# ScalarE instruction order in the lead-in turns: placement of the token-scorer evacuation relative to the layer-norm, delta and key work

A Trainium2 kernel in raw Bass, reviewed for correctness before it was run.

## The reference

~~~python
import numpy as np
import jax
import jax.numpy as jnp
def _softmax(x, axis=-1):
    return jax.nn.softmax(x, axis=axis)
def _gelu(x):
    return jax.nn.gelu(x, approximate=True)
def _silu(x):
    return jax.nn.silu(x)
def _sigmoid(x):
    return jax.nn.sigmoid(x)
def _layernorm(x, axis=-1, eps=1e-05):
    m = jnp.mean(x, axis=axis, keepdims=True)
    v = jnp.var(x, axis=axis, keepdims=True)
    return (x - m) / jnp.sqrt(v + eps)
def _scatter_add(tgt, idx, src, axis=0):
    return tgt.at[idx].add(src)
def _segment_sum(src, seg, n):
    return jax.ops.segment_sum(src, seg, n)
kernel_name = 'mk_vit_tower_d1_tok_img1024_r4_361add'
def setup_inputs(seed: int=0):
    np.random.seed(seed)
    _w = jnp.asarray
    def _rec_inputs():
        import jax
        import jax.numpy as jnp
        _rk = jax.random.key(seed)
        x = -7.10856e-05 + 0.999911 * jax.random.normal(jax.random.fold_in(_rk, 1), (16, 1, 1024, 256), jnp.float32)
        return x
    x = _rec_inputs()
    def _L0_tok_setup():
        import jax, jax.numpy as jnp
        import numpy as np
        B, T, X, D, H = (16, 1, 1024, 256, 128)
        key = jax.random.key(seed)
        k0, k1, k2 = jax.random.split(key, 3)
        s1 = 1.0 / np.sqrt(D)
        s2 = 1.0 / np.sqrt(H)
        return {'encoder_outputs': jax.random.normal(k0, (B, T, X, D), dtype=jnp.float32), 'W1': jax.random.uniform(k1, (D, H), minval=-s1, maxval=s1, dtype=jnp.float32), 'b1': jnp.zeros((H,), dtype=jnp.float32), 'W2': jax.random.uniform(k2, (H, 1), minval=-s2, maxval=s2, dtype=jnp.float32), 'b2': jnp.zeros((1,), dtype=jnp.float32)}
    _L0_tok_all = _L0_tok_setup()
    _L0_tok_in = {k: v for k, v in _L0_tok_all.items() if k in ('W1', 'b1', 'W2', 'b2')}
    del _L0_tok_all
    def _L0_attn_setup():
        import jax, jax.numpy as jnp
        import numpy as np
        T, B, D = (512, 8, 256)
        N_STATE, BLK = (256, 8)
        NB = N_STATE // BLK
        def _reference_tuple_inner(x, W_k, W_v, W_q):
            Tn, Bn, Dn = x.shape
            xf = x.reshape(Tn * Bn, Dn)
            k = (xf @ W_k.T).reshape(Tn, Bn, NB, BLK)
            v = (xf @ W_v.T).reshape(Tn, Bn, NB, BLK)
            q = (xf @ W_q.T).reshape(Tn, Bn, NB, BLK)
            S0 = jnp.zeros((Bn, NB, BLK, BLK), dtype=x.dtype)
            def step(S, kvq):
                k_t, v_t, q_t = kvq
                k_norm = k_t / (jnp.linalg.norm(k_t, axis=-1, keepdims=True) + 1e-06)
                retrieved = jnp.einsum('bnij,bnj->bni', S, k_norm)
                delta = v_t - retrieved
                S_new = jnp.tanh(S + jnp.einsum('bni,bnj->bnij', delta, k_norm))
                Sq = jnp.einsum('bnij,bnj->bni', S_new, q_t).reshape(Bn, NB * BLK)
                out = Sq * jax.nn.silu(Sq)
                return (S_new, out)
            S_final, outputs = jax.lax.scan(step, S0, (k, v, q))
            return (outputs, S_final)
        key = jax.random.key(seed)
        k1, k2, k3, k4 = jax.random.split(key, 4)
        scale = float(np.sqrt(2.0 / (N_STATE + D)))
        return {'x': jax.random.normal(k1, (T, B, D), dtype=jnp.float32), 'W_k': jax.random.normal(k2, (N_STATE, D), dtype=jnp.float32) * scale, 'W_v': jax.random.normal(k3, (N_STATE, D), dtype=jnp.float32) * scale, 'W_q': jax.random.normal(k4, (N_STATE, D), dtype=jnp.float32) * scale}
    _L0_attn_all = _L0_attn_setup()
    _L0_attn_in = {k: v for k, v in _L0_attn_all.items() if k in ('W_k', 'W_v', 'W_q')}
    del _L0_attn_all
    def _L0_ffn_setup():
        import jax, jax.numpy as jnp
        import numpy as np
        NUM_GEMMS = 8
        HIDDEN = 256
        INTER = 1024
        key = jax.random.key(seed)
        k_x, k_w1, k_b1, k_w2, k_b2 = jax.random.split(key, 5)
        x = jax.random.normal(k_x, (8, 512, HIDDEN), dtype=jnp.float32)
        s1 = 1.0 / np.sqrt(HIDDEN)
        s2 = 1.0 / np.sqrt(INTER)
        W1 = jax.random.uniform(k_w1, (NUM_GEMMS, INTER, HIDDEN), jnp.float32, -s1, s1)
        b1 = jax.random.uniform(k_b1, (NUM_GEMMS, INTER), jnp.float32, -s1, s1)
        W2 = jax.random.uniform(k_w2, (NUM_GEMMS, HIDDEN, INTER), jnp.float32, -s2, s2)
        b2 = jax.random.uniform(k_b2, (NUM_GEMMS, HIDDEN), jnp.float32, -s2, s2)
        return {'x': x, 'W1': W1, 'b1': b1, 'W2': W2, 'b2': b2}
    _L0_ffn_all = _L0_ffn_setup()
    _L0_ffn_in = {k: v for k, v in _L0_ffn_all.items() if k in ('W1', 'b1', 'W2', 'b2')}
    del _L0_ffn_all
    return {'x': x, 'L0_tok_W1': _L0_tok_in['W1'], 'L0_tok_b1': _L0_tok_in['b1'], 'L0_tok_W2': _L0_tok_in['W2'], 'L0_tok_b2': _L0_tok_in['b2'], 'L0_attn_W_k': _L0_attn_in['W_k'], 'L0_attn_W_v': _L0_attn_in['W_v'], 'L0_attn_W_q': _L0_attn_in['W_q'], 'L0_ffn_W1': _L0_ffn_in['W1'], 'L0_ffn_b1': _L0_ffn_in['b1'], 'L0_ffn_W2': _L0_ffn_in['W2'], 'L0_ffn_b2': _L0_ffn_in['b2']}
def reference(x, L0_tok_W1, L0_tok_b1, L0_tok_W2, L0_tok_b2, L0_attn_W_k, L0_attn_W_v, L0_attn_W_q, L0_ffn_W1, L0_ffn_b1, L0_ffn_W2, L0_ffn_b2):
    import jax
    import jax.numpy as jnp
    def _L0_tok_ref(encoder_outputs, W1, b1, W2, b2):
        import jax, jax.numpy as jnp
        import numpy as np
        B, T, X, D, H = (16, 1, 1024, 256, 128)
        h = jnp.tanh(encoder_outputs @ W1 + b1)
        energy = h @ W2 + b2
        energy = jnp.transpose(energy, (0, 3, 2, 1))
        weights = jax.nn.softmax(jnp.squeeze(energy, -1), axis=1)
        out = (encoder_outputs * weights[..., None]).sum(axis=1)
        return out
    def _L0_attn_ref(x, W_k, W_v, W_q):
        import jax, jax.numpy as jnp
        import numpy as np
        T, B, D = (512, 8, 256)
        N_STATE, BLK = (256, 8)
        NB = N_STATE // BLK
        def _reference_tuple_inner(x, W_k, W_v, W_q):
            Tn, Bn, Dn = x.shape
            xf = x.reshape(Tn * Bn, Dn)
            k = (xf @ W_k.T).reshape(Tn, Bn, NB, BLK)
            v = (xf @ W_v.T).reshape(Tn, Bn, NB, BLK)
            q = (xf @ W_q.T).reshape(Tn, Bn, NB, BLK)
            S0 = jnp.zeros((Bn, NB, BLK, BLK), dtype=x.dtype)
            def step(S, kvq):
                k_t, v_t, q_t = kvq
                k_norm = k_t / (jnp.linalg.norm(k_t, axis=-1, keepdims=True) + 1e-06)
                retrieved = jnp.einsum('bnij,bnj->bni', S, k_norm)
                delta = v_t - retrieved
                S_new = jnp.tanh(S + jnp.einsum('bni,bnj->bnij', delta, k_norm))
                Sq = jnp.einsum('bnij,bnj->bni', S_new, q_t).reshape(Bn, NB * BLK)
                out = Sq * jax.nn.silu(Sq)
                return (S_new, out)
            S_final, outputs = jax.lax.scan(step, S0, (k, v, q))
            return (outputs, S_final)
        return _reference_tuple_inner(x, W_k, W_v, W_q)[0]
    def _L0_ffn_ref(x, W1, b1, W2, b2):
        import jax, jax.numpy as jnp
        import numpy as np
        NUM_GEMMS = 8
        HIDDEN = 256
        INTER = 1024
        orig_shape = x.shape
        token_num = int(np.prod(orig_shape[:-1]))
        m = token_num // NUM_GEMMS
        xg = x.reshape(NUM_GEMMS, m, HIDDEN)
        h1 = jnp.einsum('gmh,goh->gmo', xg, W1) + b1[:, None, :]
        h2 = jnp.einsum('gmo,gho->gmh', h1, W2) + b2[:, None, :]
        return h2.reshape(orig_shape)
    h = _L0_tok_ref(x, L0_tok_W1, L0_tok_b1, L0_tok_W2, L0_tok_b2)
    h = h + _L0_attn_ref(_layernorm(h, axis=-1), L0_attn_W_k, L0_attn_W_v, L0_attn_W_q)
    h = h + _L0_ffn_ref(_layernorm(h, axis=-1), L0_ffn_W1, L0_ffn_b1, L0_ffn_W2, L0_ffn_b2)
    return h
_drawn_inputs = setup_inputs
def setup_inputs(seed=0):
    import zlib
    import numpy as np
    out = dict(_drawn_inputs(seed))
    spreads = {'L0_tok_b1': (0.0, 0.1)}
    factors = {'L0_ffn_b1': 5.905, 'L0_ffn_b2': 6.78}
    for name, (base, spread) in spreads.items():
        noise = np.random.default_rng([zlib.crc32(name.encode()), seed]).standard_normal(out[name].shape)
        drawn = base * np.exp(spread * noise) if base else spread * noise
        out[name] = jnp.asarray(drawn.astype(out[name].dtype))
    for name, factor in factors.items():
        out[name] = (out[name] * factor).astype(out[name].dtype)
    return out
~~~

## The kernel before

This version passed the check below.

~~~python
import concourse.bass as bass
from concourse import mybir
from contextlib import ExitStack
STEPS, BATCH, DIM = 16, 1024, 256
HIDDEN = 128
BLOCKS, BLK = 32, 8
GROUPS, INTER = 8, 1024
LN_EPS, NORM_EPS = 1e-5, 1e-6
P = 128
KT = DIM // P
SLOTS = STEPS * BATCH // P
LANES = BATCH // P
PER_GROUP = SLOTS // GROUPS
QUAD = 4
PLANE = BLOCKS * BLK
STATE = BLK * PLANE
HALF = STATE // 2
OT = INTER // P
L_XT = 25
L_TOK = 23
L_XW = 14
L_SOFT = 17
L_LN1 = 11
L_KEY = 9
L_SUM = 6
L_SEED = 5
L_NORM = 4
L_INV = 3
L_RET = 2
L_DEL = 1
L_UPD = 0
L_QRY = -1
L_OUT = -2
L_STAT2 = -3
L_LN2 = -6
L_FFN = -8
L_WC = 6
WC_PLAN = {0: ("product", 0, 0), 1: ("product", 0, 1), 2: ("transpose", 0, None),
           4: ("product", 1, 0), 5: ("product", 1, 1), 6: ("transpose", 1, None)}
FIRST_TURN, LAST_TURN = -L_XT, SLOTS - 1 - L_FFN
LOOP_FROM = 11
LOOP_TURNS = 16
LOOP_COUNT = (SLOTS - L_XT - LOOP_FROM) // LOOP_TURNS
LOOP_TO = LOOP_FROM + LOOP_COUNT * LOOP_TURNS
def vit_tower_kernel(nc, x_rows, x_cols, tok_w1, tok_b1, tok_w2, tok_b2, w_k, w_q, w_v,
                     ffn_w1, ffn_w2, ffn_b2, out):
    f32 = mybir.dt.float32
    i32 = mybir.dt.int32
    ALU = mybir.AluOpType
    ACT = mybir.ActivationFunctionType
    AX = mybir.AxisListType
    ctx = ExitStack()
    with ctx:
        def sb(name, shape, dt=f32):
            return ctx.enter_context(nc.sbuf_tensor(name, shape, dt))
        def pb(name, shape):
            return ctx.enter_context(nc.psum_tensor(name, shape, f32))
        def sem(name):
            return ctx.enter_context(nc.semaphore(name))
        state = sb("state", [P, LANES, STATE])
        ret_prod = sb("ret_prod", [P, STATE])
        out_prod = sb("out_prod", [P, STATE])
        xt_in = sb("xt_in", [P, 2, QUAD, KT, P])
        x_in = sb("x_in", [P, 2, QUAD, DIM])
        xw = sb("xw", [P, 16, DIM])
        xn = sb("xn", [P, 2, DIM])
        xnT = sb("xnT", [P, 16, KT, P])
        key = sb("key", [P, 8, DIM])
        key_sq = sb("key_sq", [P, 8, DIM])
        nkey = sb("nkey", [P, 4, DIM])
        deltaT = sb("deltaT", [P, 2, KT, P])
        silu = sb("silu", [P, 2, DIM])
        outT = sb("outT", [P, 2, KT, P])
        h2 = sb("h2", [P, 8, DIM])
        xn2 = sb("xn2", [P, 2, DIM])
        xn2T = sb("xn2T", [P, 2, KT, P])
        th = sb("th", [P, QUAD, P])
        w1g = sb("w1g", [P, OT, DIM + 1])
        w2g = sb("w2g", [P, OT, DIM])
        b2g = sb("b2g", [P, KT])
        wcT_half = sb("wcT_half", [P, DIM])
        wc_next = sb("wc_next", [P, KT, DIM])
        bc_next = sb("bc_next", [P, DIM])
        bc_col = sb("bc_col", [P, KT])
        wc = sb("wc", [P, KT, DIM])
        bc = sb("bc", [P, DIM])
        wk_s = sb("wk_s", [P, KT, DIM])
        wq_s = sb("wq_s", [P, KT, DIM])
        wv_s = sb("wv_s", [P, KT, DIM])
        tw1 = sb("tw1", [P, KT, HIDDEN])
        tb1 = sb("tb1", [P, 1])
        tw2 = sb("tw2", [P, 1])
        tb2 = sb("tb2", [P, 1])
        ident = sb("ident", [P, P])
        eul = sb("eul", [P, QUAD])
        mone = sb("mone", [P, QUAD])
        mhalf = sb("mhalf", [P, QUAD])
        energy = sb("energy", [P, 2, QUAD])
        sm = sb("sm", [P, 3, QUAD])
        weight = sb("weight", [P, 2, QUAD])
        sum1 = sb("sum1", [P, 2])
        dev = sb("dev", [P, DIM])
        nmean1 = sb("nmean1", [P, 2, QUAD])
        dev_sq1 = sb("dev_sq1", [P, 2, QUAD])
        sum2 = sb("sum2", [P, 2])
        nmean2 = sb("nmean2", [P, 2, QUAD])
        dev_sq2 = sb("dev_sq2", [P, 2, QUAD])
        ve1 = sb("ve1", [P, QUAD])
        ve2 = sb("ve2", [P, QUAD])
        rstd1 = sb("rstd1", [P, 2, QUAD])
        rstd2 = sb("rstd2", [P, 2, QUAD])
        shift1 = sb("shift1", [P, 2, QUAD])
        shift2 = sb("shift2", [P, 2, QUAD])
        QB = QUAD * BLOCKS
        sumsq = sb("sumsq", [P, 2, QB])
        root = sb("root", [P, 2, QB])
        nt = sb("nt", [P, 4, QB])
        nnorm = sb("nnorm", [P, QB])
        nrecip = sb("nrecip", [P, 2, QB])
        warm = sb("warm", [P, 1])
        upd = pb("upd", [P, STATE])
        del_b = pb("del_b", [P, 512])
        qry_b = pb("qry_b", [P, 512])
        rec_b = pb("rec_b", [P, 512])
        frt_b = pb("frt_b", [P, 512])
        setup_in = sem("setup_in")
        ident_ok = sem("ident_ok")
        warm_ok = sem("warm_ok")
        xt_loaded = [sem("xt_loaded0"), sem("xt_loaded1")]
        x_loaded = [sem("x_loaded0"), sem("x_loaded1")]
        group_in = sem("group_in")
        stored = [sem(f"stored{i}") for i in range(4)]
        tok_ready = sem("tok_ready")
        th_ready = sem("th_ready")
        en_ready = sem("en_ready")
        e_ready = sem("e_ready")
        sm_step = sem("sm_step")
        xw_ready = sem("xw_ready")
        nmean1_ok = sem("nmean1_ok")
        stat1_ok = sem("stat1_ok")
        ln1_step = sem("ln1_step")
        xn_ready = sem("xn_ready")
        tr_ready = sem("tr_ready")
        xnT_ready = sem("xnT_ready")
        xn2T_ready = sem("xn2T_ready")
        key_b_ready = sem("key_b_ready")
        key_ready = sem("key_ready")
        ksq_ready = sem("ksq_ready")
        sumsq_ok = sem("sumsq_ok")
        seed_sh = sem("seed_sh")
        seed_ok = sem("seed_ok")
        newt = sem("newt")
        NEWT = 9
        nnorm_ok = sem("nnorm_ok")
        nrec_ok = sem("nrec_ok")
        nkey_ok = sem("nkey_ok")
        ret_done = sem("ret_done")
        dT_ready = sem("dT_ready")
        dT_out = sem("dT_out")
        del_ready = sem("del_ready")
        outer_done = sem("outer_done")
        sum_done = sem("sum_done")
        state_new = sem("state_new")
        qry_ready = sem("qry_ready")
        outp_done = sem("outp_done")
        sqT_ready = sem("sqT_ready")
        silu_ready = sem("silu_ready")
        outT_ready = sem("outT_ready")
        ik_ready = sem("ik_ready")
        h2_ready = sem("h2_ready")
        sum2_ok = sem("sum2_ok")
        nmean2_ok = sem("nmean2_ok")
        stat2_ok = sem("stat2_ok")
        ln2_step = sem("ln2_step")
        xn2_ready = sem("xn2_ready")
        y_ready = sem("y_ready")
        biased = sem("biased")
        part_b_ready = sem("part_b_ready")
        part_ready = sem("part_ready")
        PARTS, PARTS_OUT = len(WC_PLAN), len(WC_PLAN) + 2 * KT
        wc_ready = sem("wc_ready")
        bc_ready = sem("bc_ready")
        gp_past = sem("gp_past")
        block = ctx.enter_context(nc.Block())
        SETUP_DMAS = 8
        class Turn:
            def __init__(self, it, n):
                self.it, self.n, self.static = it, n, isinstance(it, int)
            def has(self, lead):
                return not self.static or 0 <= self.n + lead < SLOTS
            def slot(self, lead):
                return self.n + lead
            def wait(self, eng, s, lead, per=1, part=None, start=0):
                c = per * (self.n + lead - start) + (per if part is None else part)
                if self.static:
                    c = min(c, per * (SLOTS - start))
                self._wait(eng, s, per * 16, c)
            def quad(self, lead):
                n = self.n + lead
                return n // QUAD if n % QUAD == 0 and self.has(lead) else None
            def wait_quad(self, eng, s, q, per, part):
                c = per * q + part
                self._wait(eng, s, per * 4, c)
            def _wait(self, eng, s, per_turn, c):
                assert self.static or c > 0
                if c > 0 or not self.static:
                    eng.wait_ge(s, per_turn * self.it + c)
        def first_step(t, lead):
            return t.static and t.slot(lead) < LANES
        def early(t):
            return t.static and t.n < -L_UPD
        def scorer_bank(t):
            return upd[:, t.n % 2 * 512:(t.n % 2 + 1) * 512] if early(t) else frt_b[:]
        def key_bank(t):
            return qry_b if early(t) else frt_b
        def quads_over(n):
            return min(max((n + L_TOK) // QUAD, 0), SLOTS // QUAD)
        def parts_out(n):
            g, at = (n + L_WC) // PER_GROUP, (n + L_WC) % PER_GROUP
            done = sum(1 + (plan[2] != 0) for p, plan in WC_PLAN.items() if p <= at)
            return min(max(PARTS_OUT * g + done, 0), PARTS_OUT * GROUPS)
        def part_of(t):
            g, at = (t.n + L_WC) // PER_GROUP, (t.n + L_WC) % PER_GROUP
            if at not in WC_PLAN or (t.static and not 0 <= g < GROUPS):
                return g, 0, None
            return g, sum(p < at for p in WC_PLAN), WC_PLAN[at]
        def run(eng, turn):
            for n in range(FIRST_TURN, LOOP_FROM):
                turn(Turn(0, n))
            with eng.Fori(0, LOOP_COUNT) as it:
                for n in range(LOOP_FROM, LOOP_FROM + LOOP_TURNS):
                    turn(Turn(it, n))
            for n in range(LOOP_TO, LAST_TURN + 1):
                turn(Turn(0, n))
        def planes(ap):
            return ap.rearrange("p (j n i) -> p j n i", n=BLOCKS, i=BLK)
        @block.sync
        def _(sp):
            sp.dma_start(tw1[:], tok_w1).then_inc(setup_in, 16)
            sp.dma_start(tb1[:], tok_b1).then_inc(setup_in, 16)
            sp.dma_start(tw2[:], tok_w2).then_inc(setup_in, 16)
            sp.dma_start(tb2[:], tok_b2.broadcast_to([P, 1])).then_inc(setup_in, 16)
            def load_group(g):
                sp.dma_start(w1g[:], ffn_w1[g]).then_inc(group_in, 16)
                sp.dma_start(w2g[:], ffn_w2[g]).then_inc(group_in, 16)
                sp.dma_start(b2g[:], ffn_b2[g]).then_inc(group_in, 16)
            def turn(t):
                q = t.quad(L_XT)
                if q is not None:
                    t.wait(sp, tok_ready, L_XT - QUAD - 1)
                    sp.dma_start(xt_in[:, q % 2], x_cols[4 * t.it + q]).then_inc(xt_loaded[q % 2], 16)
                if t.n == FIRST_TURN:
                    sp.dma_start(wk_s[:], w_k).then_inc(setup_in, 16)
                    sp.dma_start(wq_s[:], w_q).then_inc(setup_in, 16)
                    sp.dma_start(wv_s[:], w_v).then_inc(setup_in, 16)
                    load_group(0)
                q = t.quad(L_XW + QUAD)
                if q is not None:
                    t.wait(sp, xw_ready, L_XW - 1)
                    sp.dma_start(x_in[:, q % 2], x_rows[4 * t.it + q]).then_inc(x_loaded[q % 2], 16)
                if t.n % PER_GROUP == 3 and 0 <= t.n // PER_GROUP < GROUPS - 1:
                    g = t.n // PER_GROUP + 1
                    sp.wait_ge(part_ready, PARTS_OUT * (t.it + g))
                    load_group(t.it + g)
                if t.has(L_FFN):
                    s = t.slot(L_FFN)
                    t.wait(sp, biased, L_FFN)
                    sp.dma_start(out[16 * t.it + s], h2[:, s % 8]).then_inc(stored[s % 4], 16)
            run(sp, turn)
            for i in range(4):
                sp.wait_ge(stored[i], 16 * SLOTS // 4)
        @block.gpsimd
        def _(gp):
            nc.gpsimd.memset(ident[:], 0.0).then_inc(ident_ok, 1)
            gp.wait_ge(ident_ok, 1)
            nc.gpsimd.affine_select(out=ident[:], in_=ident[:], compare_op=ALU.not_equal, fill=1.0, base=0,
                                    pattern=[[-1, P]], channel_multiplier=1).then_inc(ident_ok, 1)
            nc.gpsimd.memset(eul[:], 2.718281828459045).then_inc(ident_ok, 1)
            nc.gpsimd.memset(mone[:], -1.0).then_inc(ident_ok, 1)
            nc.gpsimd.memset(mhalf[:], -0.5).then_inc(ident_ok, 1)
            gp.wait_ge(ident_ok, 5)
            def layer_norm(t, q, lead, stat_ok, used, step, ve, dev_sq, nmean, rstd, shift):
                t.wait(gp, stat_ok, lead + QUAD - 1)
                t.wait(gp, used, lead - QUAD - 1)
                gp.sem_inc(gp_past, 1)
                b = q % 2
                nc.gpsimd.tensor_scalar(ve[:], dev_sq[:, b], 1.0 / DIM, LN_EPS, ALU.mult, ALU.add).then_inc(step, 1)
                t.wait_quad(gp, step, q, 3, 1)
                nc.gpsimd.tensor_tensor(rstd[:, b], ve[:], mhalf[:], ALU.pow).then_inc(step, 1)
                t.wait_quad(gp, step, q, 3, 2)
                nc.gpsimd.tensor_tensor(shift[:, b], nmean[:, b], rstd[:, b], ALU.mult).then_inc(step, 1)
            def square_sums(t, q):
                t.wait(gp, ksq_ready, L_SUM + QUAD - 1)
                sq = key_sq[:, (q % 2) * QUAD:(q % 2 + 1) * QUAD]
                for i, width in enumerate((DIM // 2, DIM // 4)):
                    nc.gpsimd.tensor_tensor(sq[:, :, 0:width], sq[:, :, 0:width], sq[:, :, width:2 * width],
                                            ALU.add).then_inc(sumsq_ok, 1)
                    t.wait_quad(gp, sumsq_ok, q, 3, i + 1)
                nc.gpsimd.tensor_tensor(sumsq[:, q % 2].rearrange("p (s n) -> p s n", n=BLOCKS), sq[:, :, 0:BLOCKS],
                                        sq[:, :, BLOCKS:2 * BLOCKS], ALU.add).then_inc(sumsq_ok, 1)
            def softmax(t, q):
                t.wait_quad(gp, e_ready, q, 1, 1)
                t.wait(gp, xw_ready, L_SOFT - QUAD - 1)
                b = q % 2
                nc.gpsimd.tensor_tensor(sm[:, 0], energy[:, b], energy[:, b], ALU.subtract).then_inc(sm_step, 1)
                t.wait_quad(gp, sm_step, q, 4, 1)
                nc.gpsimd.tensor_tensor(sm[:, 1], eul[:], sm[:, 0], ALU.pow).then_inc(sm_step, 1)
                t.wait_quad(gp, sm_step, q, 4, 2)
                nc.gpsimd.tensor_tensor(sm[:, 2], sm[:, 1], mone[:], ALU.pow).then_inc(sm_step, 1)
                t.wait_quad(gp, sm_step, q, 4, 3)
                nc.gpsimd.tensor_tensor(weight[:, b], sm[:, 1], sm[:, 2], ALU.mult).then_inc(sm_step, 1)
            def key_norm(t, q):
                b = q % 2
                s = sumsq[:, b]
                k = [0]
                tt, ts = nc.gpsimd.tensor_tensor, nc.gpsimd.tensor_scalar
                def step(op, dst, *args):
                    if op is ts:
                        gp.sem_inc(gp_past, 1)
                    op(dst, *args).then_inc(newt, 1)
                    k[0] += 1
                    if k[0] < NEWT:
                        t.wait_quad(gp, newt, q, NEWT, k[0])
                t.wait_quad(gp, seed_ok, q, 2, 2)
                t.wait_quad(gp, nrec_ok, q - 1, 1, 1)
                step(tt, nt[:, 1], nt[:, 2], s, ALU.mult)
                step(ts, nt[:, 2], nt[:, 1], 0.375, -1.25, ALU.mult, ALU.add)
                step(tt, nt[:, 3], nt[:, 2], nt[:, 1], ALU.mult)
                step(ts, nt[:, 2], nt[:, 3], 1.0, 1.875, ALU.mult, ALU.add)
                step(tt, root[:, 1], root[:, 0], nt[:, 2], ALU.mult)
                step(tt, nt[:, 1], root[:, 1], s, ALU.mult)
                step(tt, nt[:, 2], nt[:, 1], root[:, 1], ALU.mult)
                step(ts, nt[:, 3], nt[:, 2], 0.5, -1.5, ALU.mult, ALU.add)
                step(tt, nt[:, 0], nt[:, 3], nt[:, 1], ALU.mult)
                assert k[0] == NEWT
            def turn(t):
                if t.has(L_RET):
                    m = t.slot(L_RET)
                    q = m // QUAD
                    t.wait_quad(gp, nrec_ok, q, 1, 1)
                    t.wait(gp, key_ready, L_RET)
                    t.wait(gp, outer_done, L_RET - 4)
                    nc.gpsimd.tensor_tensor(
                        nkey[:, m % 4].rearrange("p (j n) -> p j n", n=BLOCKS),
                        key[:, m % 8].rearrange("p (j n) -> p j n", n=BLOCKS),
                        nrecip[:, q % 2, (m % QUAD) * BLOCKS:(m % QUAD + 1) * BLOCKS].unsqueeze(1)
                        .broadcast_to([P, BLK, BLOCKS]), ALU.mult).then_inc(nkey_ok, 1)
                if t.has(L_RET) and not first_step(t, L_RET):
                    t.wait(gp, nkey_ok, L_RET)
                    t.wait(gp, dT_ready, L_RET - 1)
                    for half in range(2):
                        t.wait(gp, state_new, L_RET - LANES, per=2, part=half + 1)
                        lo = half * HALF
                        nk = nkey[:, m % 4, half * P:(half + 1) * P]
                        nc.gpsimd.tensor_tensor(
                            ret_prod[:, lo:lo + HALF].rearrange("p (c i) -> p c i", i=BLK),
                            state[:, m % LANES, lo:lo + HALF].rearrange("p (c i) -> p c i", i=BLK),
                            nk.unsqueeze(2).broadcast_to([P, P, BLK]), ALU.mult).then_inc(ret_done, 1)
                if t.has(L_FFN):
                    s = t.slot(L_FFN)
                    if s % PER_GROUP == 0:
                        gp.wait_ge(bc_ready, t.it + s // PER_GROUP + 1)
                    t.wait(gp, y_ready, L_FFN)
                    nc.gpsimd.tensor_tensor(h2[:, s % 8], h2[:, s % 8], bc[:], ALU.add).then_inc(biased, 1)
                q = t.quad(L_NORM)
                if q is not None:
                    key_norm(t, q)
                q = t.quad(L_SOFT)
                if q is not None:
                    softmax(t, q)
                q = t.quad(L_LN1)
                if q is not None:
                    layer_norm(t, q, L_LN1, stat1_ok, xn_ready, ln1_step, ve1, dev_sq1, nmean1, rstd1, shift1)
                q = t.quad(L_LN2)
                if q is not None:
                    layer_norm(t, q, L_LN2, stat2_ok, xn2_ready, ln2_step, ve2, dev_sq2, nmean2, rstd2, shift2)
                q = t.quad(L_SUM)
                if q is not None:
                    square_sums(t, q)
            run(gp, turn)
        @block.tensor
        def _(pe):
            mm = nc.tensor.matmul
            def tr(dst, src, start=False, stop=False):
                return mm(dst, src, ident[:], start=start, stop=stop, is_transpose=True, skip_group_check=True)
            def plane_sums(prod, dst, done, t, lead, start, from_slot=0):
                for j in range(BLK):
                    if j % (BLK // 2) == 0:
                        t.wait(pe, done, lead, per=2, part=j // (BLK // 2) + 1, start=from_slot)
                    for h in range(KT):
                        col = j * PLANE + h * P
                        last = tr(dst[:, h * P:(h + 1) * P], prod[:, col:col + P],
                                  start=start and j == 0 and h == 0, stop=(j == BLK - 1))
                return last
            def scorer_read(t, back):
                t.wait(pe, th_ready, L_TOK - back)
                if not t.has(L_TOK - back):
                    pe.wait_ge(e_ready, quads_over(t.n - back))
                    pe.wait_ge(part_ready, parts_out(t.n - back))
            def turn(t):
                if t.has(L_OUT):
                    t.wait(pe, dT_out, L_DEL - 1)
                    plane_sums(out_prod, rec_b, outp_done, t, L_OUT, start=True).then_inc(sqT_ready, 1)
                if t.has(L_KEY) or t.has(L_FFN):
                    if early(t):
                        t.wait(pe, xnT_ready, L_KEY - 1)
                    else:
                        t.wait(pe, ksq_ready, L_KEY - 1)
                    if not t.has(L_KEY - 1):
                        t.wait(pe, xn2T_ready, L_FFN - 1)
                        scorer_read(t, 1)
                    if t.has(L_KEY):
                        s = t.slot(L_KEY)
                        t.wait(pe, xn_ready, L_KEY)
                        for k in range(KT):
                            last = tr(frt_b[:, k * P:(k + 1) * P], xn[:, s % 2, k * P:(k + 1) * P],
                                      start=(k == 0), stop=True)
                    if t.has(L_FFN):
                        s = t.slot(L_FFN)
                        t.wait(pe, xn2_ready, L_FFN)
                        for k in range(KT):
                            last = tr(frt_b[:, DIM + k * P:DIM + (k + 1) * P], xn2[:, s % 2, k * P:(k + 1) * P],
                                      start=(k == 0 and not t.has(L_KEY)), stop=True)
                    last.then_inc(tr_ready, 1)
                if t.has(L_QRY):
                    s = t.slot(L_QRY)
                    t.wait(pe, outp_done, L_QRY - 1, per=2)
                    for k in range(KT):
                        last = mm(qry_b[:, 0:DIM], xnT[:, s % 16, k, :], wq_s[:, k, :], start=(k == 0),
                                  stop=(k == KT - 1))
                    last.then_inc(qry_ready, 1)
                if t.has(L_OUT) or t.has(L_FFN):
                    t.wait(pe, outer_done, L_UPD)
                    if t.has(L_OUT):
                        s = t.slot(L_OUT)
                        t.wait(pe, outT_ready, L_OUT)
                        for h in range(KT):
                            last = tr(del_b[:, h * P:(h + 1) * P], outT[:, s % 2, h, :], start=(h == 0), stop=True)
                    if t.has(L_FFN):
                        s = t.slot(L_FFN)
                        if not t.has(L_DEL - 1):
                            t.wait(pe, h2_ready, L_OUT - 1)
                            t.wait(pe, y_ready, L_FFN - 1)
                        t.wait(pe, xn2T_ready, L_FFN)
                        if s % PER_GROUP == 0:
                            pe.wait_ge(wc_ready, t.it + s // PER_GROUP + 1)
                        for k in range(KT):
                            last = mm(del_b[:, DIM:2 * DIM], xn2T[:, s % 2, k, :], wc[:, k, :],
                                      start=(k == 0 and not t.has(L_OUT)), stop=(k == KT - 1), skip_group_check=True)
                    last.then_inc(ik_ready, 1)
                g, part, plan = part_of(t)
                q = t.n + L_TOK - QUAD
                quad_over = q % QUAD == 0 and t.has(L_TOK - QUAD)
                opened = False
                if quad_over or t.has(L_TOK) or plan:
                    if t.n == -L_TOK:
                        pe.wait_ge(setup_in, 16 * 7)
                        pe.wait_ge(ident_ok, 2)
                    if early(t):
                        scorer_read(t, 2)
                    else:
                        t.wait(pe, xnT_ready, L_KEY)
                        t.wait(pe, xn2T_ready, L_FFN)
                bank = scorer_bank(t)
                if plan:
                    kind, h, c = plan
                    if part == 0:
                        pe.wait_ge(group_in, 48 * (t.it + g + 1))
                    if kind == "product":
                        for o in range(OT):
                            last = mm(bank[:, DIM:DIM + P + c], w2g[:, o, h * P:(h + 1) * P],
                                      w1g[:, o, c * P:(c + 1) * P + c], start=(o == 0), stop=(o == OT - 1),
                                      skip_group_check=True)
                    else:
                        assert not quad_over
                        pe.wait_ge(part_ready, PARTS_OUT * (t.it + g) + (h + 1) * PARTS_OUT // KT - 2)
                        for k in range(KT):
                            last = tr(bank[:, DIM + k * P:DIM + (k + 1) * P], wcT_half[:, k * P:(k + 1) * P],
                                      start=(k == 0), stop=True)
                        last = tr(bank[:, P:2 * P], bc_col[:, h:h + 1].broadcast_to([P, P]), stop=True)
                    opened = True
                    last.then_inc(part_b_ready, 1)
                if quad_over:
                    pe.wait_ge(th_ready, 16 * t.it + q + QUAD)
                    for i in range(QUAD):
                        last = mm(bank[:, P + i:P + i + 1], th[:, i, :], tw2[:],
                                  start=(i == 0 and not opened), stop=True, skip_group_check=True)
                    opened = True
                    last.then_inc(en_ready, 1)
                if t.has(L_TOK):
                    s = t.slot(L_TOK)
                    if s % QUAD == 0:
                        pe.wait_ge(xt_loaded[s // QUAD % 2], 32 * t.it + 16 * (s // QUAD // 2 + 1))
                    for k in range(KT):
                        last = mm(bank[:, 0:P], tw1[:, k, :], xt_in[:, s // QUAD % 2, s % QUAD, k, :],
                                  start=(k == 0 and not opened), stop=(k == KT - 1), skip_group_check=True)
                    last.then_inc(tok_ready, 1)
                if t.has(L_DEL):
                    s = t.slot(L_DEL)
                    t.wait(pe, outT_ready, L_OUT)
                    for h in range(KT):
                        for k in range(KT):
                            last = mm(rec_b[:, h * P:(h + 1) * P], wv_s[:, k, h * P:(h + 1) * P], xnT[:, s % 16, k, :],
                               start=(h == 0 and k == 0), stop=(first_step(t, L_DEL) and k == KT - 1),
                               skip_group_check=True)
                    if not first_step(t, L_DEL):
                        last = plane_sums(ret_prod, rec_b, ret_done, t, L_DEL, start=False, from_slot=LANES)
                    last.then_inc(dT_ready, 1)
                if t.has(L_KEY):
                    s = t.slot(L_KEY)
                    t.wait(pe, xnT_ready, L_KEY)
                    t.wait(pe, xn2T_ready, L_FFN)
                    if early(t):
                        t.wait(pe, ksq_ready, L_KEY - 1)
                    else:
                        scorer_read(t, 0)
                    for k in range(KT):
                        last = mm(key_bank(t)[:, 0:DIM], xnT[:, s % 16, k, :], wk_s[:, k, :], start=(k == 0),
                                  stop=(k == KT - 1))
                    last.then_inc(key_b_ready, 1)
                if t.has(L_DEL):
                    s = t.slot(L_DEL)
                    t.wait(pe, dT_out, L_DEL)
                    t.wait(pe, outer_done, L_DEL - 1)
                    t.wait(pe, h2_ready, L_OUT)
                    t.wait(pe, y_ready, L_FFN)
                    for h in range(KT):
                        last = tr(del_b[:, h * P:(h + 1) * P], deltaT[:, s % 2, h, :], start=(h == 0), stop=True)
                    last.then_inc(del_ready, 1)
            run(pe, turn)
        @block.scalar
        def _(act):
            fn = nc.scalar.activation
            act.wait_ge(ident_ok, 2)
            fn(warm[:], ident[:, 0:1], ACT.Silu).then_inc(warm_ok, 1)
            def normalise(t):
                if t.has(L_KEY):
                    s = t.slot(L_KEY)
                    qp = s // QUAD % 2
                    t.wait_quad(act, ln1_step, s // QUAD, 3, 3)
                    fn(xn[:, s % 2], xw[:, s % 16], ACT.Identity, scale=rstd1[:, qp, s % QUAD:s % QUAD + 1],
                       bias=shift1[:, qp, s % QUAD:s % QUAD + 1]).then_inc(xn_ready, 1)
                if t.has(L_FFN):
                    s = t.slot(L_FFN)
                    qp = s // QUAD % 2
                    t.wait_quad(act, ln2_step, s // QUAD, 3, 3)
                    fn(xn2[:, s % 2], h2[:, s % 8], ACT.Identity, scale=rstd2[:, qp, s % QUAD:s % QUAD + 1],
                       bias=shift2[:, qp, s % QUAD:s % QUAD + 1]).then_inc(xn2_ready, 1)
            def scorer(t):
                g, part, plan = part_of(t)
                q = t.n + L_TOK - QUAD
                quad_over = q % QUAD == 0 and t.has(L_TOK - QUAD)
                if plan or quad_over or t.has(L_TOK):
                    if t.n == -L_TOK:
                        act.wait_ge(setup_in, 16 * 7)
                    if plan:
                        act.wait_ge(part_b_ready, PARTS * (t.it + g) + part + 1)
                    if quad_over:
                        act.wait_ge(en_ready, 4 * t.it + q // QUAD + 1)
                    t.wait(act, tok_ready, L_TOK)
                bank = scorer_bank(t)
                if plan:
                    kind, h, c = plan
                    if part == 0 and (not t.static or g > 0):
                        act.wait_ge(wc_ready, t.it + g)
                    if kind == "product":
                        fn(wcT_half[:, c * P:(c + 1) * P], bank[:, DIM:DIM + P], ACT.Copy).then_inc(part_ready, 1)
                        if c == 1:
                            fn(bc_col[:, h:h + 1], bank[:, DIM + P:DIM + P + 1], ACT.Identity,
                               bias=b2g[:, h:h + 1]).then_inc(part_ready, 1)
                    else:
                        fn(wc_next[:, :, h * P:(h + 1) * P],
                           bank[:, DIM:2 * DIM].rearrange("p (k c) -> p k c", k=KT), ACT.Copy).then_inc(part_ready, 1)
                        if h == 0 and (not t.static or g > 0):
                            act.wait_ge(bc_ready, t.it + g)
                        fn(bc_next[:, h * P:(h + 1) * P], bank[:, P:2 * P], ACT.Copy).then_inc(part_ready, 1)
                if quad_over:
                    t.wait_quad(act, sm_step, q // QUAD - 2, 4, 4)
                    fn(energy[:, q // QUAD % 2], bank[:, P:P + QUAD], ACT.Identity, bias=tb2[:]).then_inc(e_ready, 1)
                if t.has(L_TOK):
                    s = t.slot(L_TOK)
                    fn(th[:, s % QUAD], bank[:, 0:P], ACT.Tanh, bias=tb1[:]).then_inc(th_ready, 1)
            def turn(t):
                if not early(t):
                    normalise(t)
                if t.has(L_FFN) and t.slot(L_FFN) % PER_GROUP == 0:
                    g = t.slot(L_FFN) // PER_GROUP
                    act.wait_ge(part_ready, PARTS_OUT * (t.it + g + 1))
                    t.wait(act, y_ready, L_FFN - 1)
                    fn(wc[:], wc_next[:], ACT.Copy).then_inc(wc_ready, 1)
                if t.has(L_OUT):
                    s = t.slot(L_OUT)
                    t.wait(act, sqT_ready, L_OUT)
                    fn(silu[:, s % 2], rec_b[:, 0:DIM], ACT.Silu).then_inc(silu_ready, 1)
                if t.has(L_KEY) or t.has(L_FFN):
                    act.wait_ge(tr_ready, 16 * t.it + t.n + L_KEY + 1)
                    if t.has(L_FFN):
                        s = t.slot(L_FFN)
                        fn(xn2T[:, s % 2].rearrange("p k b -> p (k b)"), frt_b[:, DIM:2 * DIM],
                           ACT.Copy).then_inc(xn2T_ready, 1)
                    if t.has(L_KEY):
                        s = t.slot(L_KEY)
                        t.wait(act, qry_ready, L_KEY - 16)
                        fn(xnT[:, s % 16].rearrange("p k b -> p (k b)"), frt_b[:, 0:DIM],
                           ACT.Copy).then_inc(xnT_ready, 1)
                if t.has(L_STAT2):
                    s = t.slot(L_STAT2)
                    qp, i = s // QUAD % 2, s % QUAD
                    if i == 0:
                        t.wait_quad(act, ln2_step, s // QUAD - 2, 3, 3)
                    t.wait(act, h2_ready, L_STAT2)
                    t.wait(act, stat1_ok, L_XW - 1)
                    t.wait(act, stat2_ok, L_STAT2 - 1)
                    fn(dev[:], h2[:, s % 8], ACT.Copy, accum_out=sum2[:, s % 2:s % 2 + 1]).then_inc(sum2_ok, 1)
                    t.wait(act, sum2_ok, L_STAT2)
                    fn(nmean2[:, qp, i:i + 1], sum2[:, s % 2:s % 2 + 1], ACT.Copy,
                       scale=-1.0 / DIM).then_inc(nmean2_ok, 1)
                    t.wait(act, nmean2_ok, L_STAT2)
                    fn(dev[:], h2[:, s % 8], ACT.Square, bias=nmean2[:, qp, i:i + 1],
                       accum_out=dev_sq2[:, qp, i:i + 1]).then_inc(stat2_ok, 1)
                for half in range(2):
                    if half == 1:
                        scorer(t)
                    if t.has(L_UPD):
                        s = t.slot(L_UPD)
                        lo = half * HALF
                        if first_step(t, L_UPD):
                            t.wait(act, outer_done, L_UPD)
                            fn(state[:, s % LANES, lo:lo + HALF], upd[:, lo:lo + HALF], ACT.Tanh,
                               scale=-1.0).then_inc(state_new, 1)
                        else:
                            t.wait(act, sum_done, L_UPD, per=2, part=half + 1, start=LANES)
                            fn(state[:, s % LANES, lo:lo + HALF], upd[:, lo:lo + HALF],
                               ACT.Tanh).then_inc(state_new, 1)
                if t.has(L_XW):
                    s = t.slot(L_XW)
                    qp, i = s // QUAD % 2, s % QUAD
                    if i == 0:
                        act.wait_ge(x_loaded[qp], 32 * t.it + 16 * (s // QUAD // 2 + 1))
                        t.wait_quad(act, sm_step, s // QUAD, 4, 4)
                        t.wait_quad(act, ln1_step, s // QUAD - 2, 3, 3)
                    t.wait(act, h2_ready, L_XW - 16)
                    fn(xw[:, s % 16], x_in[:, qp, i], ACT.Copy, scale=weight[:, qp, i:i + 1],
                       accum_out=sum1[:, s % 2:s % 2 + 1]).then_inc(xw_ready, 1)
                    t.wait(act, xw_ready, L_XW)
                    fn(nmean1[:, qp, i:i + 1], sum1[:, s % 2:s % 2 + 1], ACT.Copy,
                       scale=-1.0 / DIM).then_inc(nmean1_ok, 1)
                if t.has(L_DEL):
                    s = t.slot(L_DEL)
                    t.wait(act, dT_ready, L_DEL)
                    fn(deltaT[:, s % 2].rearrange("p h b -> p (h b)"), rec_b[:, 0:DIM], ACT.Copy).then_inc(dT_out, 1)
                if t.has(L_XW):
                    s = t.slot(L_XW)
                    qp, i = s // QUAD % 2, s % QUAD
                    t.wait(act, nmean1_ok, L_XW)
                    t.wait(act, stat1_ok, L_XW - 1)
                    t.wait(act, stat2_ok, L_STAT2)
                    fn(dev[:], xw[:, s % 16], ACT.Square, bias=nmean1[:, qp, i:i + 1],
                       accum_out=dev_sq1[:, qp, i:i + 1]).then_inc(stat1_ok, 1)
                if t.static and early(Turn(0, t.n + 1)):
                    normalise(Turn(0, t.n + 1))
                if t.has(L_KEY):
                    s = t.slot(L_KEY)
                    t.wait(act, key_b_ready, L_KEY)
                    t.wait(act, nkey_ok, L_KEY - 8)
                    bank = key_bank(t)
                    fn(key[:, s % 8], bank[:, 0:DIM], ACT.Copy).then_inc(key_ready, 1)
                    if s % QUAD == 0:
                        t.wait_quad(act, sumsq_ok, s // QUAD - 2, 3, 3)
                    fn(key_sq[:, s % 8], bank[:, 0:DIM], ACT.Square).then_inc(ksq_ready, 1)
                if t.has(L_FFN) and t.slot(L_FFN) % PER_GROUP == 0:
                    t.wait(act, biased, L_FFN - 1)
                    fn(bc[:], bc_next[:], ACT.Copy).then_inc(bc_ready, 1)
            run(act, turn)
        @block.vector
        def _(dve):
            tt = nc.vector.tensor_tensor
            def turn(t):
                if t.has(L_UPD):
                    s = t.slot(L_UPD)
                    t.wait(dve, nkey_ok, L_UPD)
                    t.wait(dve, del_ready, L_UPD)
                    nk = nkey[:, s % 4].rearrange("p (j n) -> p j n", n=BLOCKS)
                    delta = del_b[:, 0:DIM].rearrange("p (n i) -> p n i", i=BLK)
                    t.wait(dve, state_new, L_UPD - 1, per=2)
                    tt(planes(upd[:]), delta.unsqueeze(1).broadcast_to([P, BLK, BLOCKS, BLK]),
                       nk.unsqueeze(3).broadcast_to([P, BLK, BLOCKS, BLK]), ALU.mult).then_inc(outer_done, 1)
                if t.has(L_OUT):
                    s = t.slot(L_OUT)
                    t.wait(dve, silu_ready, L_OUT)
                    tt(outT[:, s % 2].rearrange("p h b -> p (h b)"), rec_b[:, 0:DIM], silu[:, s % 2],
                       ALU.mult).then_inc(outT_ready, 1)
                if t.has(L_UPD):
                    s = t.slot(L_UPD)
                    for half in range(0 if first_step(t, L_UPD) else 2):
                        lo = half * HALF
                        t.wait(dve, outer_done, L_UPD)
                        tt(upd[:, lo:lo + HALF], state[:, s % LANES, lo:lo + HALF], upd[:, lo:lo + HALF],
                           ALU.subtract).then_inc(sum_done, 1)
                if t.has(L_OUT) or t.has(L_FFN):
                    dve.wait_ge(ik_ready, 16 * t.it + t.n + L_OUT + 1)
                if t.has(L_OUT):
                    s = t.slot(L_OUT)
                    t.wait_quad(dve, stored[s % 4], (s - 8) // 4, 16, 16)
                    tt(h2[:, s % 8], del_b[:, 0:DIM], xw[:, s % 16], ALU.add).then_inc(h2_ready, 1)
                if t.has(L_FFN):
                    s = t.slot(L_FFN)
                    tt(h2[:, s % 8], del_b[:, DIM:2 * DIM], h2[:, s % 8], ALU.add).then_inc(y_ready, 1)
                if t.has(L_QRY):
                    s = t.slot(L_QRY)
                    t.wait(dve, qry_ready, L_QRY)
                    t.wait(dve, sqT_ready, L_QRY - 1)
                    for half in range(2):
                        lo = half * HALF
                        t.wait(dve, state_new, L_QRY, per=2, part=half + 1)
                        tt(out_prod[:, lo:lo + HALF].rearrange("p (c i) -> p c i", i=BLK),
                           state[:, s % LANES, lo:lo + HALF].rearrange("p (c i) -> p c i", i=BLK),
                           qry_b[:, half * P:(half + 1) * P].unsqueeze(2).broadcast_to([P, P, BLK]),
                           ALU.mult).then_inc(outp_done, 1)
                q = t.quad(L_INV)
                if q is not None:
                    t.wait_quad(dve, newt, q, NEWT, NEWT)
                    t.wait(dve, nkey_ok, L_INV - QUAD - 1)
                    nc.vector.tensor_scalar(nnorm[:], nt[:, 0], 1.0, -NORM_EPS, ALU.mult, ALU.add).then_inc(nnorm_ok, 1)
                    t.wait_quad(dve, nnorm_ok, q, 1, 1)
                    nc.vector.reciprocal(nrecip[:, q % 2], nnorm[:]).then_inc(nrec_ok, 1)
                q = t.quad(L_SEED)
                if q is not None:
                    t.wait_quad(dve, sumsq_ok, q, 3, 3)
                    t.wait_quad(dve, newt, q - 1, NEWT, NEWT)
                    nc.vector.tensor_scalar(nt[:, 3].bitcast(i32), sumsq[:, q % 2].bitcast(i32), 1, None,
                                            ALU.logical_shift_right).then_inc(seed_sh, 1)
                    t.wait_quad(dve, seed_sh, q, 1, 1)
                    nc.vector.tensor_scalar(root[:, 0].bitcast(i32), nt[:, 3].bitcast(i32), -1.0, float(0x5f3759df),
                                            ALU.mult, ALU.add).then_inc(seed_ok, 1)
                    t.wait_quad(dve, seed_ok, q, 2, 1)
                    tt(nt[:, 2], root[:, 0], root[:, 0], ALU.mult).then_inc(seed_ok, 1)
            run(dve, turn)
def kernel(x, L0_tok_W1, L0_tok_b1, L0_tok_W2, L0_tok_b2, L0_attn_W_k, L0_attn_W_v, L0_attn_W_q,
           L0_ffn_W1, L0_ffn_b1, L0_ffn_W2, L0_ffn_b2):
    import numpy as np
    import concourse.bacc as bacc
    from concourse import mybir
    from concourse.bass_utils import run_bass_kernel_spmd
    rows = np.asarray(x).reshape(SLOTS, P, DIM)
    x_rows = rows.reshape(SLOTS // QUAD, QUAD, P, DIM).transpose(0, 2, 1, 3)
    x_cols = rows.reshape(SLOTS // QUAD, QUAD, P, KT, P).transpose(0, 4, 1, 3, 2)
    def jn(w):
        return np.asarray(w).reshape(BLOCKS, BLK, KT, P).transpose(3, 2, 1, 0).reshape(P, KT, DIM)
    arrays = {
        "x_rows": x_rows,
        "x_cols": x_cols,
        "tok_w1": np.asarray(L0_tok_W1).reshape(KT, P, HIDDEN).transpose(1, 0, 2),
        "tok_b1": np.asarray(L0_tok_b1).reshape(P, 1),
        "tok_w2": np.asarray(L0_tok_W2),
        "tok_b2": np.asarray(L0_tok_b2).reshape(1, 1),
        "w_k": jn(L0_attn_W_k),
        "w_q": jn(L0_attn_W_q),
        "w_v": np.asarray(L0_attn_W_v).reshape(DIM, KT, P).transpose(2, 1, 0),
        "ffn_w1": np.concatenate([np.asarray(L0_ffn_W1).reshape(GROUPS, P, OT, DIM),
                                  np.asarray(L0_ffn_b1).reshape(GROUPS, P, OT, 1)], axis=3),
        "ffn_w2": np.asarray(L0_ffn_W2).transpose(0, 2, 1).reshape(GROUPS, P, OT, DIM),
        "ffn_b2": np.asarray(L0_ffn_b2).reshape(GROUPS, KT, P).transpose(0, 2, 1),
    }
    arrays = {name: np.ascontiguousarray(a) for name, a in arrays.items()}
    nc = bacc.Bacc("TRN2", target_bir_lowering=False, num_devices=1)
    args = [nc.dram_tensor(name, a.shape, mybir.dt.float32, kind="ExternalInput").ap() for name, a in arrays.items()]
    out = nc.dram_tensor("out", (SLOTS, P, DIM), mybir.dt.float32, kind="ExternalOutput").ap()
    by_name = dict(zip(arrays, args))
    vit_tower_kernel(nc, out=out, **by_name)
    r = run_bass_kernel_spmd(nc, [arrays], core_ids=[0])
    return r.results[0]["out"].reshape(STEPS, BATCH, DIM)
~~~

## The change

In the lead-in turns (n < 0) the state update is not yet running, so the scorer's place between the two tanh halves serves no purpose there. The change runs `scorer(t)` later in those turns. It comes after the weighting, the layer-norm statistics, the delta copy and the next turn's normalise, and just before the key evacuation. The work that leads to the first recurrence step then goes first on ScalarE while the scorer fills the remaining time. Steady-state turns keep their order.

~~~diff
--- before.py
+++ after.py
@@ -618,9 +618,9 @@
                     t.wait(act, nmean2_ok, L_STAT2)
                     fn(dev[:], h2[:, s % 8], ACT.Square, bias=nmean2[:, qp, i:i + 1],
                        accum_out=dev_sq2[:, qp, i:i + 1]).then_inc(stat2_ok, 1)
                 for half in range(2):
-                    if half == 1:
+                    if half == 1 and not early(t):
                         scorer(t)
                     if t.has(L_UPD):
                         s = t.slot(L_UPD)
                         lo = half * HALF
@@ -658,8 +658,10 @@
                     fn(dev[:], xw[:, s % 16], ACT.Square, bias=nmean1[:, qp, i:i + 1],
                        accum_out=dev_sq1[:, qp, i:i + 1]).then_inc(stat1_ok, 1)
                 if t.static and early(Turn(0, t.n + 1)):
                     normalise(Turn(0, t.n + 1))
+                if early(t):
+                    scorer(t)
                 if t.has(L_KEY):
                     s = t.slot(L_KEY)
                     t.wait(act, key_b_ready, L_KEY)
                     t.wait(act, nkey_ok, L_KEY - 8)
~~~

## The check

The check is the build for the chip, then a run in the instruction-level simulator with its race detector on. The run must end, and the outputs must be finite and agree with the reference within bounds. The ways it can end:

A. it passes
B. a data race: two accesses to the same memory (SBUF, PSUM or DRAM) that nothing orders, a PSUM bank conflict among them
C. a semaphore race: a wait that different increments can meet, or an increment or clear that is not ordered with a wait and can change what the wait sees
D. deadlock or hang: instructions wait on each other for ever, whether the build finds the cycle, the simulator stops, or the run times out
E. NaN or inf turns up in an output or on the way
F. wrong values: finite, but they differ from the reference by more than the check allows
G. a read of memory that was never written or still holds another tile's data, or an access out of bounds
H. the build refuses the kernel: no space, an operand or instruction that the hardware rules do not allow, or a check of the builder such as low-precision accumulation
I. the chip stops the program with an error

## The review, before the run

Only the ScalarE order in turns -25..-1 changes. No increment or wait is added or removed, so all semaphore totals stand. What can break is any ordering that relied on the scorer's old position.

**Deadlock.**
- In turn n the scorer waits on `tok_ready`, `en_ready` and `part_b_ready` from PE's scorer section of the same turn.
- That section waits on `scorer_read(t, 2)` (th of turn n-2), on th of turn n-1 for the energies, and on `part_ready` from earlier turns.
- The work now ahead of the scorer waits on softmax three turns back, LN1 at least one turn back, and `dT_ready` at n = -1. PE issues that product without needing this turn's scorer.
- No cycle.

**Scorer buffers.**
- `th`, `energy`, `wcT_half` and `bc_col` are still written in turn order behind the same waits.
- Quad Q's energy is read in turn 4Q-19, its softmax runs in turn 4Q-17 and xw needs it in turn 4Q-14. This is safe.
- PE refills an early bank, `upd[:, t.n % 2 * 512:...]`, only after th of turn n-2, which is the last scorer read of that bank. This is safe.

**`key_bank` (`qry_b`), `frt_b`, `dev`, `xw`, `xn`.** Their relative order is unchanged. PE's turn-0 transposes wait on `ksq_ready` of slot 8, which still follows scorer(-1). Safe.

**`upd` handover from scorer to recurrence.** This place deserves the least trust.
- In the lead-in `upd` doubles as the scorer's PSUM. At n = 0 VectorE writes all of it: `tt(planes(upd[:]), ...)` for slot 0.
- The last early scorer is n = -1. `early` is `t.n < -L_UPD`, so -1 counts as early.
- Its bank is -1 % 2 = 1, which is `upd[:, 512:1024]`. With L_WC = 6, `at` is 5, so the plan is ("product", 1, 1).
- ScalarE therefore reads columns 768:896 into `wcT_half`, column 896 into `bc_col`, and columns 512:640 into `th`.

What VectorE waits on before the slot-0 outer product:
- `nkey_ok` for slot 0. This goes back to the key of ScalarE turn -9, then the norm chain.
- `state_new` for slot -1. The count is 2·(-1)+2 = 0, so no wait is emitted.
- `del_ready` for slot 0. PE signals it in turn -1 after `t.wait(pe, dT_out, L_DEL)`, the ScalarE deltaT copy of turn -1. Its `outer_done`, `h2_ready` and `y_ready` waits have non-positive counts.
- PE's other waits in turn -1 are `xn_ready` slot 8 (turn -2), `xnT_ready` slot 7 (turn -2) and slot 8 (before the scorer in that turn), `ksq_ready` slot 7 (turn -2) and th of turn -3.
- VectorE's own seed work at n = -1 waits on quad 1's `sumsq_ok`. That needs ksq of slot 7, from ScalarE turn -2.

Before the change the scorer preceded the deltaT copy, so `dT_out` for slot 0 implied that scorer(-1) had finished reading. Now scorer(-1) follows `dT_out` and the stat1 Square. No wait in the chain `dT_out` → `del_ready` → outer covers it.

The first signal that follows scorer(-1) on another path is `ksq_ready` or `key_ready` of slot 8. The slot-0 outer product waits on neither.

So ScalarE's three reads and VectorE's write touch the same bytes of one PSUM bank with nothing between them. The seed work may delay VectorE enough for the timing to come out right, but that is not an order. If VectorE wins, th of slot 22 and part of group 0's fused weights come from outer-product data. The Trainium skill's PSUM page also makes simultaneous ScalarE and VectorE access to one bank and quadrant a collision.

Bank 0, used by scorer(-2), is safe because all of ScalarE turn -2 precedes `dT_out` of turn -1.

**Shapes, dtypes, numerics, space.** Untouched.

Chances: A 0.07, B 0.84, C 0.01, D 0.02, E 0.01, F 0.03, G 0.01, H 0.005, I 0.005.

Forecast: B.

## The result

The version failed with a data race.

~~~text
PsumBankConflict: PSUM bank conflict (core 0): DVE WRITE(upd) and the earlier Activation READ(upd) both use PSUM bank 1, partitions 0-31, and nothing orders them: the earlier instruction is Activation instruction #114 and engine DVE is only synchronized with Activation instructions through #110. Two engines may not access one 2048-byte PSUM bank within the same 32-partition quadrant at the same time, reads included and whether or not their bytes overlap (here partitions 0-127 on Activation and 0-127 on DVE): the bank is one single-ported RAM per partition and the hardware does not arbitrate. On trn2 the NEFF runs to completion and NRT reports TRAINIUM_NC_ERROR_TYPE_PSUM_COLLISION (NRT_EXEC_COMPLETED_WITH_ERR, code 1004), a colliding read can return corrupted data and a colliding Activation or DVE write is mostly dropped; measured for every pairing of a PE write, an Activation read or write and a DVE read or write in one block, clean across quadrants and across banks. Order the two with a semaphore wait, or put them on different banks. (neuron-cc's scheduler fences such pairs, in a pass concourse does not run; Tile serializes the accesses to each PSUM bank.)
Prior Instruction I-7669 : ACT Activation out=[dt.float32@th_set+256:[[512, 128], [1, 128]]] in=[dt.float32@upd_set+512:[[2048, 128], [1, 128]], dt.float32@tb1_set:[[1, 128], [1, 1]], 1, 0] func=ActivationFunctionType.Tanh  update:S[th_ready]++1
Current Instruction I-10294 : DVE TensorTensor wait:S[del_ready]>=1 out=[dt.float32@upd_set:[[2048, 128], [1, 2048]]] in=[dt.float32@del_b_set:[[512, 128], [0, 8], [1, 256]], dt.float32@nkey_set:[[1024, 128], [1, 256], [0, 8]]] op=AluOpType.mult  update:S[outer_done]++1
~~~

## The repair

A later version passed the same check. Against the failing version:

~~~diff
--- before.py
+++ after.py
@@ -684,6 +684,8 @@
                     t.wait(dve, del_ready, L_UPD)
                     nk = nkey[:, s % 4].rearrange("p (j n) -> p j n", n=BLOCKS)
                     delta = del_b[:, 0:DIM].rearrange("p (n i) -> p n i", i=BLK)
+                    if t.static and t.n == -L_UPD:
+                        t.wait(dve, th_ready, L_TOK - 1)
                     t.wait(dve, state_new, L_UPD - 1, per=2)
                     tt(planes(upd[:]), delta.unsqueeze(1).broadcast_to([P, BLK, BLOCKS, BLK]),
                        nk.unsqueeze(3).broadcast_to([P, BLK, BLOCKS, BLK]), ALU.mult).then_inc(outer_done, 1)
~~~

## Why

**The fault.** In the lead-in turns the scorer works in banks of `upd`: `return upd[:, t.n % 2 * 512:(t.n % 2 + 1) * 512] if early(t) else frt_b[:]`. The recurrence takes `upd` over in turn 0, when VectorE writes all 2048 columns with `tt(planes(upd[:]), ...)`. No wait in that handover named the scorer of turn -1. It relied on ScalarE's program order, and the change broke that order.

The last early scorer is at n = -1. It uses bank 1, columns 512 to 1023. Its part of the plan is `5: ("product", 1, 1)`, because -1 + L_WC = 5. It issues three reads: the copy into `wcT_half`, the `bc_col` activation, and the Tanh of slot -1 + 23 = 22.

VectorE's slot-0 outer product waits on `nkey_ok`, `del_ready` and `state_new`. The `state_new` count is 2·(-1) + 2 = 0, so no wait is emitted. PE raises `del_ready` for slot 0 in turn -1 after `t.wait(pe, dT_out, L_DEL)`. The latest ScalarE instruction behind that chain is therefore the `deltaT` copy of turn -1.

- **Before the change:** the scorer ran ahead of the second tanh half, and so ahead of the `deltaT` copy. `dT_out` then also covered the scorer's reads.
- **After the change:** the scorer sits behind `dT_out`, and nothing covers its reads.

The message's numbers fit. From the `deltaT` copy through the Tanh, ScalarE turn -1 issues these instructions:

1. the `deltaT` copy, #110;
2. the `stat1_ok` Square, #111;
3. the `wcT_half` copy, #112;
4. the `bc_col` activation, #113;
5. the Tanh, #114.

No normalise falls between them, because `early(Turn(0, 0))` is false. The tool says that DVE is synchronised only through #110 and that the prior instruction is #114. The prior instruction's operands agree: it reads `upd_set+512` and writes `th_set+256`, which is `th[:, 2]`, and 22 % 4 = 2. The current instruction carries `wait:S[del_ready]>=1`, which is slot 0. By the same count #112 and #113 are unordered too, although the tool names only #114.

**The repair.** All of it bears on the fault. In turn 0 VectorE now runs `t.wait(dve, th_ready, L_TOK - 1)`. The count is 0 + 22 + 1 = 23, and the 23rd increment of `th_ready` comes from the Tanh of slot 22. In `scorer` that Tanh is issued after the `wcT_half` and `bc_col` reads, so one wait covers all three. Bank 0, last read in turn -2, lies earlier still.

The guard `t.static and t.n == -L_UPD` limits the wait to turn 0. That is enough: from n = 0 the scorer uses `frt_b`, and later outer products follow this one on VectorE.

The wait adds a real order between the read and the write, so it cures the fault and does not merely silence the check. It closes no cycle: the Tanh needs PE's scorer matmul of turn -1, which PE issues ahead of the `del_ready` transposes. The repaired version passed.

**Not settled.** The message reports a missing order. It does not show whether the two accesses overlapped in simulated time, or whether any value was wrong.

## On a chip

Yes, if the two meet in time: the Trainium skill's PSUM page says that ScalarE and VectorE on one bank and quadrant at once raise PSUM_COLLISION, and that a colliding read mostly gets wrong data. If VectorE wrote first without an overlap, the code shows that `th` of slot 22, and possibly the group-0 weights, would be taken from outer-product data. Whether the timing on a chip brings either about is not shown.

## The review in hindsight

The forecast was right, and so was the place. The deciding step was to take the memory that changes owner at n = 0, list every wait ahead of VectorE's first write to `upd`, and trace each back to the last ScalarE instruction it covers. `dT_out` of turn -1 came out as the latest, with the moved scorer behind it. The tool's #110 is that `deltaT` copy. All three reads that the review listed lie beyond it.

One trace was loose. The review took `nkey_ok` for slot 0 back to "the key of ScalarE turn -9, then the norm chain" and gave that chain no turn. The norm is computed per quad and also needs `key_sq` of slot 3, from turn -6. Both lie before turn -1, so the conclusion stands.

## What to carry to other kernels

When a block of instructions moves later within one engine's stream, look for semaphores that are incremented between its old place and its new one. Any other engine that relied on such an increment to cover the block has lost that order, unless another wait still covers it, even though no count has changed. Start with memory that changes owner, such as PSUM lent to one phase and then taken over by another, and trace the new owner's first write back to the last access by the old one. A wait on the old owner's last reading instruction, at its exact count, does not lean on where an unrelated increment stands. Check that every other access by the old owner is ordered before that instruction, as the `wcT_half` and `bc_col` reads are here.
